# A change to a kernel

A Trainium2 kernel in Tile for eight cores. Each change is traced through the code before it is run; then its result is given, and at the end why.

## The inputs

From the reference program:

~~~python
kernel_name = 'mk_adaln_d1_jaxref_r8_edb1f9'
~~~

The reference program's inputs, by name, type and shape, before any split over the cores:

~~~text
L0_attn_x: bfloat16 [1, 2048, 256]
L0_attn_A_log: bfloat16 [256, 16]
L0_attn_D_param: bfloat16 [256]
L0_attn_x_proj_w: bfloat16 [160, 256]
L0_attn_dt_proj_w: bfloat16 [256, 128]
L0_attn_dt_proj_b: bfloat16 [256]
L0_ffn_gate_w: bfloat16 [704, 256]
L0_ffn_up_w: bfloat16 [704, 256]
L0_ffn_down_w: bfloat16 [256, 704]
L0_ffn_gate_s: bfloat16 [704]
L0_ffn_up_s: bfloat16 [704]
L0_ffn_down_s: bfloat16 [256]
L0_c: bfloat16 [1, 256]
L0_wmod: bfloat16 [256, 1536]
~~~

## The kernel

This version passes the check below.

~~~python
import numpy as np
import concourse.bass as bass
import concourse.tile as tile
from concourse import mybir
DT = mybir.dt
ALU = mybir.AluOpType
AF = mybir.ActivationFunctionType
AX = mybir.AxisListType
F32, BF = DT.float32, DT.bfloat16
NR = 88
EIGHT = ("core_a", "core_b", "hbm")
ALL = [list(range(8))]
def input_shard_spec():
    return {"L0_attn_x": (None, EIGHT, None), "L0_ffn_gate_w": (EIGHT, None), "L0_ffn_up_w": (EIGHT, None),
            "L0_ffn_down_w": (EIGHT, None), "L0_ffn_gate_s": (EIGHT,), "L0_ffn_up_s": (EIGHT,), "L0_ffn_down_s": (EIGHT,)}
def kernel(tc, ins, outs):
    nc = tc.nc
    V, S, P, T, Y = nc.vector, nc.scalar, nc.gpsimd, nc.tensor, nc.sync
    out = outs[0]
    x = ins["L0_attn_x"][0]
    mask_tab = nc.inline_tensor(np.tril(np.ones((8, 8), np.float32), -1), name="mask_tab")
    pid = nc.sync.partition_id()
    with tc.sbuf_pool(name="sb", bufs=1) as sb, tc.psum_pool(name="ps", bufs=1) as ps, \
            tc.tile_pool(name="dr", bufs=1, space=bass.MemoryType.DRAM) as dr:
        def t(shape, dt, name):
            return sb.tile(shape, dt, name=name)
        everyS = t([128, 8, 2], F32, "everyS")
        everyH = [t([128, 8, 16], F32, "everyH%d" % h) for h in range(2)]
        full = [t([128, 8, 256], BF, "full%d" % j) for j in range(2)]
        everyW = t([128, 8, 576], BF, "everyW")
        shared = [everyW[:], everyS[:], everyH[0][:], everyH[1][:], full[0][:], full[1][:]]
        eng = mybir.EngineType
        with tc.manual_schedule(engines={eng.PE, eng.DVE, eng.Activation, eng.Pool, eng.SP}):
            xt = t([128, 2, 256], BF, "xt")
            wmod = t([128, 2, 1536], BF, "wmod")
            ccol = t([128, 2], BF, "ccol")
            dtw = t([128, 2, 128], BF, "dtw")
            xpw = t([128, 256], BF, "xpw")
            bcw = t([32, 256], BF, "bcw")
            alog = t([128, 2, 16], BF, "alog")
            dtb = t([1, 256], BF, "dtb")
            dpar = t([128, 2], BF, "dpar")
            mask = t([128, 8], F32, "mask")
            sc = t([NR, 2], BF, "sc")
            dns = t([32, 1], BF, "dns")
            wn = t([NR, 2, 256], BF, "wn")
            dwn = t([32, 8, 96], BF, "dwn")
            wmg = t([128, 2, 128], BF, "wmg")
            sendW = t([128, 576], BF, "sendW")
            ident = t([128, 128], BF, "ident")
            zeros = t([128, 512], BF, "zeros")
            ones = t([1, 256], BF, "ones")
            mhalf = t([128, 2], F32, "mhalf")
            dumi = t([1, 1], F32, "dumi")
            dumo = t([1, 8], F32, "dumo")
            apr = [t([128, 16, 128], F32, "apr%d" % h) for h in range(2)]
            hs = [t([128, 16, 128], BF, "hs%d" % h) for h in range(2)]
            E = [t([128, 16, 130], BF, "E%d" % h) for h in range(2)]
            wa = [t([128, 16, 128], BF, "wa%d" % h) for h in range(2)]
            qq = [t([128, 16, 128], BF, "qq%d" % h) for h in range(2)]
            ae = [t([128, 16, 128], BF, "ae%d" % h) for h in range(2)]
            G = [t([128, 16, 128], BF, "G%d" % h) for h in range(2)]
            ch = [[t([128, 16, 128], BF, "ch%d%d" % (h, j)) for j in range(2)] for h in range(2)]
            ec = [[t([128, 16, 128], BF, "ec%d%d" % (h, j)) for j in range(2)] for h in range(2)]
            sendH = [t([128, 16], F32, "sendH%d" % h) for h in range(2)]
            hc = [t([128, 16], F32, "hc%d" % h) for h in range(2)]
            hw = [t([128, 16, 8], F32, "hw%d" % h) for h in range(2)]
            dH = [t([128, 16, 128], BF, "dH%d" % h) for h in range(2)]
            W = t([128, 2, 16, 8], F32, "W")
            py = [ps.tile([128, 256], F32, name="py%d" % j, tag="py%d" % j, bufs=1) for j in range(2)]
            def pa():
                return ps.tile([128, 512], F32, name="pa", tag="pa", bufs=3)
            def pb():
                return ps.tile([128, 512], F32, name="pb", tag="pb", bufs=2)
            def pm():
                return ps.tile([128, 512], F32, name="pm", tag="pm", bufs=1)
            def fl(ap):
                return ap.rearrange("p a b -> p (a b)")
            def diag(out_ap, col, n):
                P.affine_select(out=out_ap, in_=col.unsqueeze(2).to_broadcast([128, n, 128]), compare_op=ALU.is_equal,
                                fill=0.0, base=0, pattern=[[0, n], [-1, 128]], channel_multiplier=1)
            V.memset(wmg[:], 0.0)
            V.memset(dwn[:, :, 88:96], 0.0)
            wmv = ins["L0_wmod"].rearrange("(k p) n -> p k n", p=128)
            Y.dma_start(out=xt[:], in_=x.rearrange("(p two) d -> p two d", two=2))
            S.dma_start(out=dtw[:], in_=ins["L0_attn_dt_proj_w"].rearrange("(k p) r -> p k r", p=128))
            P.dma_start(out=alog[:], in_=ins["L0_attn_A_log"].rearrange("(k p) n -> p k n", p=128))
            Y.dma_start(out=ccol[:], in_=ins["L0_c"].rearrange("o (k p) -> p (o k)", p=128))
            Y.dma_start(out=xpw[:], in_=ins["L0_attn_x_proj_w"][0:128, :])
            Y.dma_start(out=wmod[:, :, 0:512], in_=wmv[:, :, 0:512])
            Y.dma_start(out=bcw[:], in_=ins["L0_attn_x_proj_w"][128:160, :])
            Y.dma_start(out=dtb[:], in_=ins["L0_attn_dt_proj_b"][:].unsqueeze(0))
            Y.dma_start(out=wmod[:, :, 512:1280], in_=wmv[:, :, 512:1280])
            Y.dma_start(out=dpar[:], in_=ins["L0_attn_D_param"].rearrange("(k p) -> p k", p=128))
            Y.dma_start(out=dns[:], in_=ins["L0_ffn_down_s"].rearrange("(p o) -> p o", o=1))
            for j, nm in enumerate(("gate", "up")):
                Y.dma_start(out=sc[:, j:j + 1], in_=ins["L0_ffn_%s_s" % nm].rearrange("(p o) -> p o", o=1))
            Y.dma_start(out=wmg[:, :, 0:32], in_=wmv[:, :, bass.ds(pid * 32 + 1280, 32)])
            Y.dma_start(out=mask[:], in_=mask_tab[bass.ds(pid, 1), :].to_broadcast([128, 8]))
            V.memset(ident[:], 0.0)
            V.memset(zeros[:], 0.0)
            V.memset(mhalf[:], -0.5)
            V.memset(dumi[:], 0.0)
            V.memset(ones[:], 1.0)
            S.activation(out=dumo[:, 0:1], in_=dumi[:], func=AF.Exp)
            P.affine_select(out=ident[:], in_=ident[:], compare_op=ALU.not_equal, fill=1.0, base=0,
                            pattern=[[-1, 128]], channel_multiplier=1)
            for h in range(2):
                P.memset(apr[h][:, :, 0:1], 0.0)
                P.memset(E[h][:, :, 0:1], 1.0)
                P.memset(ch[h][0][:, :, 0:1], 0.0)
            def warm(k):
                for _ in range(k):
                    p = pm()
                    T.matmul(p[:], zeros[:, 0:128], zeros[:], start=True, stop=True)
            for j in range(2):
                T.matmul(py[j][:], zeros[:, 0:128], zeros[:, 0:256], start=True, stop=False, skip_group_check=True)
            warm(3)
            st = t([128, 2, 6], F32, "st")
            mv = t([128, 2, 2], F32, "mv")
            ve = t([128, 2], F32, "ve")
            rs = t([128, 2], F32, "rs")
            xn = t([128, 2, 256], BF, "xn")
            sg = t([128, 2], F32, "sg")
            cs = t([128, 2], BF, "cs")
            mod = t([128, 6, 2], F32, "mod")
            Aexp = t([128, 2, 16], F32, "Aexp")
            An = t([128, 2, 16], BF, "An")
            dA = [t([128, 16, 128], BF, "dA%d" % h) for h in range(2)]
            def modul(lo, hi, c):
                p = pa()
                for m in range(lo, hi):
                    for h in range(2):
                        for k in range(2):
                            c0 = m * 256 + h * 128
                            T.matmul(p[:, m * 2 + h:m * 2 + h + 1], wmg[:, k, :] if m == 5 else wmod[:, k, c0:c0 + 128], cs[:, k:k + 1],
                                     start=(k == 0), stop=(k == 1))
                return p
            def modev(p, lo, hi, c):
                V.tensor_copy(out=mod[:, lo:hi, :].rearrange("p a b -> p (a b)"), in_=p[:, lo * 2:hi * 2])
                V.tensor_scalar(out=mod[:, c, :], in0=mod[:, c, :], scalar1=1.0, scalar2=None, op0=ALU.add)
            for j in range(2):
                V.bn_stats(out=st[:, j, :], in_=xt[:, j, :])
            for j in range(2):
                V.bn_aggr(out=mv[:, j, :], in_=st[:, j, :])
            V.tensor_scalar(out=ve[:], in0=mv[:, :, 1], scalar1=1e-5, scalar2=None, op0=ALU.add)
            P.tensor_tensor(out=rs[:], in0=ve[:], in1=mhalf[:], op=ALU.pow)
            S.activation(out=sg[:], in_=ccol[:], func=AF.Exp, scale=-1.0)
            V.tensor_scalar(out=sg[:], in0=sg[:], scalar1=1.0, scalar2=None, op0=ALU.add)
            V.reciprocal(out=sg[:], in_=sg[:])
            V.tensor_tensor(out=cs[:], in0=sg[:], in1=ccol[:], op=ALU.mult)
            for j in range(2):
                V.tensor_scalar(out=xn[:, j, :], in0=xt[:, j, :], scalar1=mv[:, j, 0:1], scalar2=rs[:, j:j + 1],
                                op0=ALU.subtract, op1=ALU.mult)
            dtwT = t([128, 256], BF, "dtwT")
            pw = ps.tile([128, 2, 128], BF, name="pw", tag="pb", bufs=2)
            for k in range(2):
                T.transpose(pw[:, k, :], dtw[:, k, :], ident[:])
            S.copy(out=dtwT[:], in_=fl(pw[:]))
            warm(1)
            S.activation(out=Aexp[:], in_=alog[:], func=AF.Exp)
            V.tensor_scalar(out=An[:], in0=Aexp[:], scalar1=-1.0, scalar2=None, op0=ALU.mult)
            diag(dA[0][:], An[:, 0, :], 16)
            w2 = t([128, 2, 256], BF, "w2")
            pq = pb()
            for k in range(2):
                T.matmul(pq[:, k * 256:(k + 1) * 256], xpw[:, k * 128:(k + 1) * 128], dtwT[:], start=True, stop=True)
            S.copy(out=fl(w2[:]), in_=pq[:])
            S.activation(out=dumo[:, 1:2], in_=Aexp[0:1, 0, 0:1], func=AF.Softplus)
            modev(modul(0, 2, 1), 0, 2, 1)
            wbc = t([128, 2, 32], BF, "wbc")
            pw2 = ps.tile([128, 2, 32], BF, name="pw2", tag="pb", bufs=2)
            for k in range(2):
                T.transpose(pw2[:, k, :], bcw[:, k * 128:(k + 1) * 128], ident[0:32, 0:32])
            dx = t([128, 2, 256], BF, "dx")
            dxt = t([128, 2, 256], BF, "dxt")
            dsum = t([128, 2, 128], BF, "dsum")
            Sb = t([128, 2, 128], BF, "Sb")
            sendS = t([128, 2], F32, "sendS")
            cbm = t([128, 16], F32, "cbm")
            cb = t([128, 1], F32, "cb")
            dcb = t([128, 128], BF, "dcb")
            dD = t([128, 2, 128], BF, "dD")
            gt = t([128, 2, 2], F32, "gt")
            gm = t([128, 2, 2], F32, "gm")
            dsf = t([32, 1], F32, "dsf")
            ddn = t([32, 32], BF, "ddn")
            z = t([128, 2, 128], BF, "z")
            dga = t([128, 2, 128], BF, "dga")
            mga = t([128, 2, 8], F32, "mga")
            dpg = t([128, 2], F32, "dpg")
            dsc = t([NR, 2, 96], BF, "dsc")
            Sm = t([128, 2, 8], F32, "Sm")
            Sp = t([128, 2, 8], F32, "Sp")
            px = ps.tile([128, 2, 256], BF, name="px", tag="pa", bufs=3)
            for j in range(2):
                for h in range(2):
                    T.transpose(px[:, h, j * 128:(j + 1) * 128], xn[:, j, h * 128:(h + 1) * 128], ident[:])
            pd = pb()
            for h in range(2):
                T.matmul(pd[:, h * 256:(h + 1) * 256], dtb[:, h * 128:(h + 1) * 128], ones[:], start=(h == 0), stop=False, skip_group_check=True)
            pmo = modul(2, 6, 4)
            hT = t([128, 2, 256], BF, "hT")
            V.tensor_scalar(out=hT[:, 0, :], in0=px[:, 0, :], scalar1=mod[:, 1, 0:1], scalar2=mod[:, 0, 0:1],
                            op0=ALU.mult, op1=ALU.add)
            V.tensor_scalar(out=hT[:, 1, :], in0=px[:, 1, :], scalar1=mod[:, 1, 1:2], scalar2=mod[:, 0, 1:2],
                            op0=ALU.mult, op1=ALU.add)
            V.tensor_copy(out=wbc[:], in_=pw2[:])
            pbt = pm()
            for j in range(2):
                for k in range(2):
                    T.matmul(pbt[:, j * 32:(j + 1) * 32], hT[:, k, j * 128:(j + 1) * 128], wbc[:, k, :],
                             start=(k == 0), stop=(k == 1))
            bct = t([128, 2, 32], BF, "bct")
            V.tensor_copy(out=fl(bct[:]), in_=pbt[:, 0:64])
            modev(pmo, 2, 6, 4)
            V.tensor_scalar(out=gt[:], in0=mod[:].rearrange("p (a three) h -> p a three h", three=3)[:, :, 2, :], scalar1=0.0, scalar2=2.0, op0=ALU.is_ge, op1=ALU.mult)
            V.scalar_tensor_tensor(out=gm[:], in0=mod[:].rearrange("p (a three) h -> p a three h", three=3)[:, :, 2, :], scalar=-1.0, in1=mod[:].rearrange("p (a three) h -> p a three h", three=3)[:, :, 2, :], op0=ALU.mult, op1=ALU.max)
            V.tensor_tensor(out=cbm[:], in0=bct[:, 0, 0:16], in1=bct[:, 0, 16:32], op=ALU.mult)
            V.tensor_scalar(out=gm[:], in0=gm[:], scalar1=0.25, scalar2=None, op0=ALU.max)
            V.tensor_reduce(out=cb[:], in_=cbm[:], op=ALU.add, axis=AX.X)
            V.scalar_tensor_tensor(out=gt[:], in0=gt[:], scalar=-1.0, in1=gm[:], op0=ALU.add, op1=ALU.mult)
            for k in range(2):
                for h in range(2):
                    T.matmul(pd[:, h * 256:(h + 1) * 256], w2[:, k, h * 128:(h + 1) * 128], hT[:, k, :], start=False, stop=(k == 1), skip_group_check=True)
            dl = t([128, 2, 256], BF, "dl")
            S.activation(out=fl(dl[:]), in_=pd[:], func=AF.Softplus)
            S.activation(out=dumo[:, 2:3], in_=dl[0:1, 0, 0:1], func=AF.Exp)
            pcc = pb()
            for k in range(2):
                T.matmul(pcc[0:16, 0:256], wbc[:, k, 16:32], hT[:, k, :], start=(k == 0), stop=(k == 1))
            cc16 = t([16, 256], BF, "cc16")
            M = [t([128, 16, 128], BF, "M%d" % j) for j in range(2)]
            for q, j in ((0, 1), (0, 0), (1, 1)):
                diag(M[j][:, q * 8:q * 8 + 8, :], bct[:, j, q * 8:q * 8 + 8], 8)
            with tc.collective(replica_groups=ALL, shared_outs=shared, sems=6) as cc:
                def bcast(i, dst, srcap, acq):
                    cc.remote_dma_broadcast_einops(dst, srcap, remote_sem=cc.sems[i], repeat="R p f -> S p R f")
                    cc.wait_inc(cc.sems[i], 16, acquire=[acq])
                def A1(g):
                    h, ns = g // 4, slice((g % 4) * 4, (g % 4) * 4 + 4)
                    pe = pa()
                    T.matmul(pe[:], dl[:, h, 128:256], fl(dA[h][:, ns, :]), start=True, stop=True)
                    S.activation(out=fl(wa[h][:, ns, :]), in_=pe[:], func=AF.Exp)
                def A2(g):
                    h, ns = g // 4, slice((g % 4) * 4, (g % 4) * 4 + 4)
                    pe = pa()
                    for n in range(4):
                        T.matmul(pe[:, n * 128:(n + 1) * 128], dA[h][:, (g % 4) * 4 + n, :], dsum[:, h, :], start=True, stop=True)
                    S.activation(out=apr[h][:, ns, 1:128], in_=pe[:].rearrange("p (n k) -> p n k", n=4)[:, :, 1:128], func=AF.Exp)
                def Q(g):
                    h, ns = g // 4, slice((g % 4) * 4, (g % 4) * 4 + 4)
                    V.tensor_tensor(out=qq[h][:, ns, :], in0=wa[h][:, ns, :],
                                    in1=dxt[:, 0:1, h * 128:(h + 1) * 128].to_broadcast([128, 4, 128]), op=ALU.mult)
                pps = {}
                def PP(g):
                    h, ns = g // 4, slice((g % 4) * 4, (g % 4) * 4 + 4)
                    pp = pps[g] = pb()
                    T.matmul(pp[:], dxt[:, 1, h * 128:(h + 1) * 128], fl(M[1][:, ns, :]), start=True, stop=False, skip_group_check=True)
                    for n in range(4):
                        m = (g % 4) * 4 + n
                        T.matmul(pp[:, n * 128:(n + 1) * 128], qq[h][:, m, :], M[0][:, m, :], start=False, stop=(n == 3), skip_group_check=True)
                def SC(g):
                    h, ns = g // 4, slice((g % 4) * 4, (g % 4) * 4 + 4)
                    V.tensor_tensor_scan(out=fl(hs[h][:, ns, :]), data0=fl(apr[h][:, ns, :]), data1=pps[g][:],
                                         initial=0.0, op0=ALU.mult, op1=ALU.add)
                def P2x(g, rhs, o):
                    pe = pa()
                    for n in range(4):
                        T.matmul(pe[:, n * 128:(n + 1) * 128], dA[g // 4][:, (g % 4) * 4 + n, :], rhs, start=True, stop=True)
                    S.activation(out=o, in_=pe[:].rearrange("p (n k) -> p n k", n=4), func=AF.Exp)
                def P2a(g):
                    h, ns = g // 4, slice((g % 4) * 4, (g % 4) * 4 + 4)
                    P2x(g, dl[:, h, 0:128], ae[h][:, ns, :])
                def P2b(g):
                    h, ns = g // 4, slice((g % 4) * 4, (g % 4) * 4 + 4)
                    P2x(g, Sb[:, h, :], E[h][:, ns, 1:129])
                def mul(e, o, a, b, n0, n1):
                    e.tensor_tensor(out=o[:, n0:n1, :], in0=a[:, n0:n1, :], in1=b[:, n0:n1, :], op=ALU.mult)
                CR = t([128, 16, 256], BF, "CR")
                Co, Ce = CR[:, :, 128:256], CR[:, :, 0:128]
                def mG(e, h, n0, n1):
                    mul(e, G[h], ae[h], Ce, n0, n1)
                def mEC(e, h, j, n0, n1):
                    if j:
                        mul(e, ec[h][1], E[h][:, :, 1:129], Co, n0, n1)
                    else:
                        mul(e, ec[h][0], E[h][:, :, 0:128], G[h], n0, n1)
                def mCH(e, h, j, n0, n1):
                    if j:
                        mul(e, ch[h][1], hs[h], Co, n0, n1)
                    else:
                        mul(e, ch[h][0][:, :, 1:128], hs[h][:, :, 0:127], G[h][:, :, 1:128], n0, n1)
                def carry(h):
                    V.tensor_tensor(out=hw[h][:], in0=W[:, h], in1=everyH[h][:].rearrange("p j n -> p n j"), op=ALU.mult)
                    V.tensor_reduce(out=hc[h][:], in_=hw[h][:], op=ALU.add, axis=AX.X)
                V.tensor_copy(out=cc16[:], in_=pcc[0:16, 0:256])
                cdr = dr.tile([16, 256], BF, name="cdr")
                Y.dma_start(out=cdr[:], in_=cc16[:])
                Y.dma_start(out=CR[:], in_=cdr[:].unsqueeze(0).to_broadcast([128, 16, 256]))
                for j, nm in enumerate(("gate", "up")):
                    Y.dma_start(out=wn[:, j, :], in_=ins["L0_ffn_%s_w" % nm][:, :])
                Y.dma_start(out=dwn[:, :, 0:88], in_=ins["L0_ffn_down_w"].rearrange("p (r c) -> p r c", r=8))
                V.tensor_tensor(out=dx[:], in0=dl[:], in1=hT[:], op=ALU.mult)
                V.tensor_tensor(out=dsum[:], in0=dl[:, :, 0:128], in1=dl[:, :, 128:256], op=ALU.add)
                def SB(h):
                    V.tensor_tensor_scan(out=Sb[:, h, :], data0=dsum[:, h, :], data1=zeros[:, 0:128], initial=0.0, op0=ALU.add, op1=ALU.add)
                SB(0)
                A1(0)
                pdx = ps.tile([128, 2, 256], BF, name="pdx", tag="pm", bufs=1)
                for j in range(2):
                    for h in range(2):
                        T.transpose(pdx[:, j, h * 128:(h + 1) * 128], dx[:, h, j * 128:(j + 1) * 128], ident[:])
                V.tensor_copy(out=dxt[:], in_=pdx[:])
                SB(1)
                V.tensor_copy(out=sendS[:], in_=Sb[:, :, 127])
                bcast(0, everyS[:], sendS[:], everyS[:])
                diag(M[0][:, 8:16, :], bct[:, 0, 8:16], 8)
                diag(dA[1][:], An[:, 1, :], 16)
                A2(0)
                A1(1)
                A2(1)
                A1(2)
                Q(0)
                V.tensor_tensor(out=dsf[:], in0=gt[0:32, 1, 0:1], in1=dns[:], op=ALU.mult)
                for j in range(2):
                    V.tensor_scalar(out=dsc[:, j, :], in0=ident[0:NR, 0:96], scalar1=sc[:, j:j + 1], scalar2=None, op0=ALU.mult)
                V.tensor_scalar(out=ddn[:], in0=ident[0:32, 0:32], scalar1=dsf[:], scalar2=None, op0=ALU.mult)
                V.tensor_tensor(out=dpg[:], in0=gt[:, 0, :], in1=dpar[:], op=ALU.mult)
                V.tensor_scalar(out=dcb[:], in0=ident[:], scalar1=cb[:], scalar2=None, op0=ALU.mult)
                diag(dga[:], gt[:, 0, :], 2)
                diag(dD[:], dpg[:], 2)
                Q(1)
                PP(0)
                A2(2)
                A1(3)
                SC(0)
                PP(1)
                A2(3)
                Q(2)
                SC(1)
                P2a(0)
                P2b(0)
                PP(2)
                A1(4)
                A2(4)
                Q(3)
                SC(2)
                P2a(1)
                PP(3)
                P2b(1)
                V.tensor_tensor(out=Sm[:], in0=everyS[:].rearrange("p j h -> p h j"), in1=mask[:].unsqueeze(1).to_broadcast([128, 2, 8]), op=ALU.mult)
                for h in range(2):
                    V.tensor_scalar(out=mga[:, h, :], in0=mask[:], scalar1=gt[:, 0, h:h + 1], scalar2=None, op0=ALU.mult)
                    V.tensor_tensor_scan(out=Sp[:, h, :], data0=Sm[:, h, :], data1=zeros[:, 0:8], initial=0.0, op0=ALU.add, op1=ALU.add)
                Q(4)
                for h in range(2):
                    V.tensor_scalar(out=Sp[:, h, :], in0=Sp[:, h, :], scalar1=-1.0, scalar2=Sp[:, h, 7:8], op0=ALU.mult, op1=ALU.add)
                for h in range(2):
                    P.tensor_tensor(out=W[:, h], in0=An[:, h, :].unsqueeze(2).to_broadcast([128, 16, 8]),
                                    in1=Sp[:, h, :].unsqueeze(1).to_broadcast([128, 16, 8]), op=ALU.mult)
                mG(P, 0, 0, 4)
                SC(3)
                V.tensor_copy(out=sendH[0][:], in_=hs[0][:, :, 127])
                bcast(1, everyH[0][:], sendH[0][:], everyH[0][:])
                mG(P, 0, 4, 8)
                A1(5)
                A2(5)
                PP(4)
                P2a(2)
                P2b(2)
                S.activation(out=W[:], in_=W[:], func=AF.Exp)
                for h in range(2):
                    P.tensor_tensor(out=W[:, h], in0=W[:, h], in1=mga[:, h:h + 1, :].to_broadcast([128, 16, 8]), op=ALU.mult)
                mG(P, 0, 8, 12)
                Q(5)
                SC(4)
                A1(6)
                PP(5)
                A2(6)
                P2a(3)
                P2b(3)
                mG(P, 0, 12, 16)
                mEC(P, 0, 1, 0, 8)
                Q(6)
                SC(5)
                PP(6)
                A1(7)
                A2(7)
                P2a(4)
                P2b(4)
                pw3 = pm()
                for j in range(2):
                    for k in range(2):
                        c0 = (j * 2 + k) * 96
                        T.matmul(pw3[:, c0:c0 + 96], wn[:, j, k * 128:(k + 1) * 128], dsc[:, j, :], start=True, stop=True)
                svw = sendW[:].rearrange("p (c q) -> p c q", c=16)
                S.copy(out=svw[:, :, 0:24].rearrange("p c (jk a) -> p jk c a", a=6), in_=pw3[:, 0:384].rearrange("p (jk c a) -> p jk c a", jk=4, c=16))
                pw4 = pm()
                for a in range(6):
                    T.matmul(pw4[:, a * 32:a * 32 + 32], fl(dwn[:])[:, a::6], ddn[:], start=True, stop=True)
                S.copy(out=svw[:, :, 24:36].rearrange("p c (a e) -> p a c e", a=6), in_=pw4[:, 0:192].rearrange("p (a c e) -> p a c e", a=6, c=16))
                Q(7)
                SC(6)
                PP(7)
                carry(0)
                SC(7)
                V.tensor_copy(out=sendH[1][:], in_=hs[1][:, :, 127])
                bcast(2, everyH[1][:], sendH[1][:], everyH[1][:])
                bcast(5, everyW[:], sendW[:], everyW[:])
                diag(dH[0][:], hc[0][:], 16)
                mEC(P, 0, 1, 8, 16)
                pz = pm()
                for h in range(2):
                    T.matmul(pz[:, h * 128:(h + 1) * 128], dxt[:, 0, h * 128:(h + 1) * 128], dcb[:], start=True, stop=True)
                P2a(5)
                P2b(5)
                P2a(6)
                P2b(6)
                S.copy(out=fl(z[:]), in_=pz[:, 0:256])
                P2a(7)
                P2b(7)
                for j in range(2):
                    for h in range(2):
                        T.matmul(py[j][:, h * 128:(h + 1) * 128], hT[:, h, j * 128:(j + 1) * 128], dD[:, h, :], start=False, stop=False, skip_group_check=True)
                for h in range(2):
                    T.matmul(py[0][:, h * 128:(h + 1) * 128], z[:, h, :], dga[:, h, :], start=False, stop=False, skip_group_check=True)
                for j in range(2):
                    T.matmul(py[j][:], ident[:], xt[:, j, :], start=False, stop=False, skip_group_check=True)
                def ysum(h, j, a, rhs, last=False):
                    for n in range(16):
                        T.matmul(py[j][:, h * 128:(h + 1) * 128], a[:, n, :], rhs[:, h, :] if rhs is dga else rhs[:, n, :], start=False,
                                 stop=(last and n == 15), skip_group_check=True)
                mCH(V, 1, 1, 0, 16)
                mCH(V, 0, 1, 0, 16)
                ysum(1, 1, ch[1][1], dga)
                mEC(V, 1, 1, 0, 16)
                ysum(0, 1, ch[0][1], dga)
                carry(1)
                diag(dH[1][:, 8:16, :], hc[1][:, 8:16], 8)
                for n in range(8):
                    if n < 4:
                        V.tensor_scalar(out=dH[1][:, n, :], in0=ident[:], scalar1=hc[1][:, n:n + 1], scalar2=None, op0=ALU.mult)
                    else:
                        S.activation(out=dH[1][:, n, :], in_=ident[:], func=AF.Copy, scale=hc[1][:, n:n + 1])
                mCH(V, 0, 0, 0, 16)
                ysum(0, 1, ec[0][1], dH[0])
                mG(P, 1, 0, 4)
                mG(P, 1, 4, 8)
                ysum(1, 1, ec[1][1], dH[1], True)
                S.activation(out=dumo[:, 3:4], in_=dH[1][0:1, 7, 0:1], func=AF.Silu)
                mEC(V, 0, 0, 0, 16)
                ysum(0, 0, ch[0][0], dga)
                x1 = t([128, 2, 256], F32, "x1")
                st2 = t([128, 2, 6], F32, "st2")
                mv2 = t([128, 2, 2], F32, "mv2")
                rs2 = t([128, 2], F32, "rs2")
                xn2 = [[t([128, 128], BF, "xn2%d%d" % (j, h)) for h in range(2)] for j in range(2)]
                h2 = [[t([128, 128], BF, "h2%d%d" % (j, h)) for h in range(2)] for j in range(2)]
                sil = t([128, 2, 6, 128], BF, "sil")
                hd = t([128, 2, 6, 128], BF, "hd")
                res = t([128, 2, 256], BF, "res")
                ov = out[0].rearrange("(r p two) d -> p r two d", r=8, two=2)
                def x1stat(j):
                    V.bn_stats(out=st2[:, j, :], in_=py[j][:])
                    V.bn_aggr(out=mv2[:, j, :], in_=st2[:, j, :])
                    V.tensor_scalar(out=rs2[:, j:j + 1], in0=mv2[:, j, 1:2], scalar1=1e-5, scalar2=None, op0=ALU.add)
                    P.tensor_tensor(out=rs2[:, j:j + 1], in0=rs2[:, j:j + 1], in1=mhalf[:, 0:1], op=ALU.pow)
                def xnorm(j):
                    for h in range(2):
                        V.tensor_scalar(out=xn2[j][h][:], in0=py[j][:, h * 128:(h + 1) * 128], scalar1=mv2[:, j, 0:1], scalar2=rs2[:, j:j + 1],
                                        op0=ALU.subtract, op1=ALU.mult)
                    pt = [ps.tile([128, 128], BF, name="pt%d" % h, tag=tg, bufs=b) for h, (tg, b) in enumerate((("pb", 2), ("pm", 1)))]
                    for h in range(2):
                        T.transpose(pt[h][:], xn2[j][h][:], ident[:])
                    S.activation(out=h2[j][0][:], in_=pt[0][:], func=AF.Identity, scale=mod[:, 4, 0:1], bias=mod[:, 3, 0:1])
                    V.tensor_scalar(out=h2[j][1][:], in0=pt[1][:], scalar1=mod[:, 4, 1:2], scalar2=mod[:, 3, 1:2],
                                    op0=ALU.mult, op1=ALU.add)
                def x1copy(j):
                    S.copy(out=x1[:, j, :], in_=py[j][:])
                pgs = {}
                def GU(j, a):
                    pg = pgs[j, a] = pa()
                    for g_, nm in enumerate(("gate", "up")):
                        for it in range(a, a + 2):
                            c0 = (g_ * 2 + it - a) * 128
                            for k in range(2):
                                T.matmul(pg[:, c0:c0 + 128], fl(everyW[:])[:, (g_ * 2 + k) * 6 + it::36], h2[j][k][:], start=(k == 0), stop=(k == 1))
                    S.activation(out=fl(sil[:, j, a:a + 2, :]), in_=pg[:, 0:256], func=AF.Silu)
                def HD(j, a):
                    V.tensor_tensor(out=fl(hd[:, j, a:a + 2, :]), in0=fl(sil[:, j, a:a + 2, :]), in1=pgs[j, a][:, 256:512], op=ALU.mult)
                pos = {}
                def DN(j, a, b):
                    if a == 0:
                        pos[j] = pb()
                    for it in range(a, b):
                        T.matmul(pos[j][:, 0:256].rearrange("p (rc e) -> p rc e", e=2), hd[:, j, it, :],
                                 everyW[:].rearrange("p r (c q) -> p (r c) q", q=36)[:, :, 24 + it * 2:26 + it * 2], start=(it == 0), stop=(it == 5))
                def FIN(j):
                    V.tensor_tensor(out=res[:, j, :], in0=pos[j][:, 0:256], in1=x1[:, j, :], op=ALU.add)
                    bcast(4 - j, full[j][:], res[:, j, :], full[j][:])
                    Y.dma_start(out=ov[:, :, j, :], in_=full[j][:])
                x1stat(1)
                mG(V, 1, 12, 16)
                mG(P, 1, 8, 12)
                ysum(0, 0, ec[0][0], dH[0])
                xnorm(1)
                mCH(V, 1, 0, 0, 16)
                GU(1, 0)
                x1copy(1)
                GU(1, 2)
                GU(1, 4)
                ysum(1, 0, ch[1][0], dga)
                HD(1, 0)
                HD(1, 2)
                mEC(V, 1, 0, 0, 16)
                ysum(1, 0, ec[1][0], dH[1], True)
                HD(1, 4)
                DN(1, 0, 6)
                x1stat(0)
                FIN(1)
                xnorm(0)
                x1copy(0)
                GU(0, 0)
                GU(0, 2)
                GU(0, 4)
                HD(0, 0)
                HD(0, 2)
                DN(0, 0, 4)
                HD(0, 4)
                DN(0, 4, 6)
                FIN(0)
~~~

## The check

Each version is built for the chip and then run in the instruction-level simulator with its race detector on. The run must end, and the outputs must be finite and agree with the reference within bounds. A version can fail by a data race, a semaphore race, a deadlock, NaN or inf, wrong values, a read of memory that it has not written, or a refusal by the build. The simulator fills memory that was never written with NaN and refuses most reads of bytes that still belong to an earlier tile. Tile gives a tile its slot at its first write; tiles of one tag take their slots in the order in which the code first writes them, while other ready work may be reordered; a deadlock over slots is found when the kernel is built.

## Change 1, to the kernel above

~~~diff
--- before.py
+++ after.py
@@ -109,10 +109,10 @@
                 P.memset(apr[h][:, :, 0:1], 0.0)
                 P.memset(E[h][:, :, 0:1], 1.0)
                 P.memset(ch[h][0][:, :, 0:1], 0.0)
-            def warm(k):
+            def warm(k, n=512):
                 for _ in range(k):
                     p = pm()
-                    T.matmul(p[:], zeros[:, 0:128], zeros[:], start=True, stop=True)
+                    T.matmul(p[:, 0:n], zeros[:, 0:128], zeros[:, 0:n], start=True, stop=True)
             for j in range(2):
                 T.matmul(py[j][:], zeros[:, 0:128], zeros[:, 0:256], start=True, stop=False, skip_group_check=True)
             warm(3)
@@ -124,11 +124,9 @@
             sg = t([128, 2], F32, "sg")
             cs = t([128, 2], BF, "cs")
             mod = t([128, 6, 2], F32, "mod")
-            Aexp = t([128, 2, 16], F32, "Aexp")
-            An = t([128, 2, 16], BF, "An")
+            Ap = t([128, 2, 16], BF, "Ap")
             dA = [t([128, 16, 128], BF, "dA%d" % h) for h in range(2)]
-            def modul(lo, hi, c):
-                p = pa()
+            def modul(lo, hi, p):
                 for m in range(lo, hi):
                     for h in range(2):
                         for k in range(2):
@@ -158,16 +156,18 @@
                 T.transpose(pw[:, k, :], dtw[:, k, :], ident[:])
             S.copy(out=dtwT[:], in_=fl(pw[:]))
             warm(1)
-            S.activation(out=Aexp[:], in_=alog[:], func=AF.Exp)
-            V.tensor_scalar(out=An[:], in0=Aexp[:], scalar1=-1.0, scalar2=None, op0=ALU.mult)
-            diag(dA[0][:], An[:, 0, :], 16)
+            warm(1, 192)
+            S.activation(out=Ap[:], in_=alog[:], func=AF.Exp)
+            diag(dA[0][:], Ap[:, 0, :], 16)
+            diag(dA[1][:, 0:4, :], Ap[:, 1, 0:4], 4)
             w2 = t([128, 2, 256], BF, "w2")
             pq = pb()
             for k in range(2):
                 T.matmul(pq[:, k * 256:(k + 1) * 256], xpw[:, k * 128:(k + 1) * 128], dtwT[:], start=True, stop=True)
             S.copy(out=fl(w2[:]), in_=pq[:])
-            S.activation(out=dumo[:, 1:2], in_=Aexp[0:1, 0, 0:1], func=AF.Softplus)
-            modev(modul(0, 2, 1), 0, 2, 1)
+            S.activation(out=dumo[:, 1:2], in_=Ap[0:1, 0, 0:1], func=AF.Softplus)
+            warm(1, 96)
+            modev(modul(0, 2, pa()), 0, 2, 1)
             wbc = t([128, 2, 32], BF, "wbc")
             pw2 = ps.tile([128, 2, 32], BF, name="pw2", tag="pb", bufs=2)
             for k in range(2):
@@ -199,39 +199,34 @@
             pd = pb()
             for h in range(2):
                 T.matmul(pd[:, h * 256:(h + 1) * 256], dtb[:, h * 128:(h + 1) * 128], ones[:], start=(h == 0), stop=False, skip_group_check=True)
-            pmo = modul(2, 6, 4)
+            warm(3)
             hT = t([128, 2, 256], BF, "hT")
             V.tensor_scalar(out=hT[:, 0, :], in0=px[:, 0, :], scalar1=mod[:, 1, 0:1], scalar2=mod[:, 0, 0:1],
                             op0=ALU.mult, op1=ALU.add)
             V.tensor_scalar(out=hT[:, 1, :], in0=px[:, 1, :], scalar1=mod[:, 1, 1:2], scalar2=mod[:, 0, 1:2],
                             op0=ALU.mult, op1=ALU.add)
             V.tensor_copy(out=wbc[:], in_=pw2[:])
+            for j in range(2):
+                V.tensor_scalar(out=dsc[:, j, :], in0=ident[0:NR, 0:96], scalar1=sc[:, j:j + 1], scalar2=None, op0=ALU.mult)
+            for k in range(2):
+                for h in range(2):
+                    T.matmul(pd[:, h * 256:(h + 1) * 256], w2[:, k, h * 128:(h + 1) * 128], hT[:, k, :], start=False, stop=(k == 1), skip_group_check=True)
             pbt = pm()
             for j in range(2):
                 for k in range(2):
                     T.matmul(pbt[:, j * 32:(j + 1) * 32], hT[:, k, j * 128:(j + 1) * 128], wbc[:, k, :],
                              start=(k == 0), stop=(k == 1))
             bct = t([128, 2, 32], BF, "bct")
+            pcc = pb()
+            for k in range(2):
+                T.matmul(pcc[0:16, 0:256], wbc[:, k, 16:32], hT[:, k, :], start=(k == 0), stop=(k == 1))
             V.tensor_copy(out=fl(bct[:]), in_=pbt[:, 0:64])
-            modev(pmo, 2, 6, 4)
-            V.tensor_scalar(out=gt[:], in0=mod[:].rearrange("p (a three) h -> p a three h", three=3)[:, :, 2, :], scalar1=0.0, scalar2=2.0, op0=ALU.is_ge, op1=ALU.mult)
-            V.scalar_tensor_tensor(out=gm[:], in0=mod[:].rearrange("p (a three) h -> p a three h", three=3)[:, :, 2, :], scalar=-1.0, in1=mod[:].rearrange("p (a three) h -> p a three h", three=3)[:, :, 2, :], op0=ALU.mult, op1=ALU.max)
-            V.tensor_tensor(out=cbm[:], in0=bct[:, 0, 0:16], in1=bct[:, 0, 16:32], op=ALU.mult)
-            V.tensor_scalar(out=gm[:], in0=gm[:], scalar1=0.25, scalar2=None, op0=ALU.max)
-            V.tensor_reduce(out=cb[:], in_=cbm[:], op=ALU.add, axis=AX.X)
-            V.scalar_tensor_tensor(out=gt[:], in0=gt[:], scalar=-1.0, in1=gm[:], op0=ALU.add, op1=ALU.mult)
-            for k in range(2):
-                for h in range(2):
-                    T.matmul(pd[:, h * 256:(h + 1) * 256], w2[:, k, h * 128:(h + 1) * 128], hT[:, k, :], start=False, stop=(k == 1), skip_group_check=True)
             dl = t([128, 2, 256], BF, "dl")
             S.activation(out=fl(dl[:]), in_=pd[:], func=AF.Softplus)
             S.activation(out=dumo[:, 2:3], in_=dl[0:1, 0, 0:1], func=AF.Exp)
-            pcc = pb()
-            for k in range(2):
-                T.matmul(pcc[0:16, 0:256], wbc[:, k, 16:32], hT[:, k, :], start=(k == 0), stop=(k == 1))
             cc16 = t([16, 256], BF, "cc16")
             M = [t([128, 16, 128], BF, "M%d" % j) for j in range(2)]
-            for q, j in ((0, 1), (0, 0), (1, 1)):
+            for q, j in ((0, 1), (0, 0)):
                 diag(M[j][:, q * 8:q * 8 + 8, :], bct[:, j, q * 8:q * 8 + 8], 8)
             with tc.collective(replica_groups=ALL, shared_outs=shared, sems=6) as cc:
                 def bcast(i, dst, srcap, acq):
@@ -241,13 +236,13 @@
                     h, ns = g // 4, slice((g % 4) * 4, (g % 4) * 4 + 4)
                     pe = pa()
                     T.matmul(pe[:], dl[:, h, 128:256], fl(dA[h][:, ns, :]), start=True, stop=True)
-                    S.activation(out=fl(wa[h][:, ns, :]), in_=pe[:], func=AF.Exp)
+                    S.activation(out=fl(wa[h][:, ns, :]), in_=pe[:], func=AF.Exp, scale=-1.0)
                 def A2(g):
                     h, ns = g // 4, slice((g % 4) * 4, (g % 4) * 4 + 4)
                     pe = pa()
                     for n in range(4):
                         T.matmul(pe[:, n * 128:(n + 1) * 128], dA[h][:, (g % 4) * 4 + n, :], dsum[:, h, :], start=True, stop=True)
-                    S.activation(out=apr[h][:, ns, 1:128], in_=pe[:].rearrange("p (n k) -> p n k", n=4)[:, :, 1:128], func=AF.Exp)
+                    S.activation(out=apr[h][:, ns, 1:128], in_=pe[:].rearrange("p (n k) -> p n k", n=4)[:, :, 1:128], func=AF.Exp, scale=-1.0)
                 def Q(g):
                     h, ns = g // 4, slice((g % 4) * 4, (g % 4) * 4 + 4)
                     V.tensor_tensor(out=qq[h][:, ns, :], in0=wa[h][:, ns, :],
@@ -268,7 +263,7 @@
                     pe = pa()
                     for n in range(4):
                         T.matmul(pe[:, n * 128:(n + 1) * 128], dA[g // 4][:, (g % 4) * 4 + n, :], rhs, start=True, stop=True)
-                    S.activation(out=o, in_=pe[:].rearrange("p (n k) -> p n k", n=4), func=AF.Exp)
+                    S.activation(out=o, in_=pe[:].rearrange("p (n k) -> p n k", n=4), func=AF.Exp, scale=-1.0)
                 def P2a(g):
                     h, ns = g // 4, slice((g % 4) * 4, (g % 4) * 4 + 4)
                     P2x(g, dl[:, h, 0:128], ae[h][:, ns, :])
@@ -305,59 +300,70 @@
                 V.tensor_tensor(out=dsum[:], in0=dl[:, :, 0:128], in1=dl[:, :, 128:256], op=ALU.add)
                 def SB(h):
                     V.tensor_tensor_scan(out=Sb[:, h, :], data0=dsum[:, h, :], data1=zeros[:, 0:128], initial=0.0, op0=ALU.add, op1=ALU.add)
+                V.tensor_tensor(out=cbm[:], in0=bct[:, 0, 0:16], in1=bct[:, 0, 16:32], op=ALU.mult)
                 SB(0)
+                V.tensor_reduce(out=cb[:], in_=cbm[:], op=ALU.add, axis=AX.X)
                 A1(0)
                 pdx = ps.tile([128, 2, 256], BF, name="pdx", tag="pm", bufs=1)
                 for j in range(2):
                     for h in range(2):
                         T.transpose(pdx[:, j, h * 128:(h + 1) * 128], dx[:, h, j * 128:(j + 1) * 128], ident[:])
+                SB(1)
                 V.tensor_copy(out=dxt[:], in_=pdx[:])
-                SB(1)
                 V.tensor_copy(out=sendS[:], in_=Sb[:, :, 127])
                 bcast(0, everyS[:], sendS[:], everyS[:])
+                diag(M[1][:, 8:16, :], bct[:, 1, 8:16], 8)
                 diag(M[0][:, 8:16, :], bct[:, 0, 8:16], 8)
-                diag(dA[1][:], An[:, 1, :], 16)
+                diag(dA[1][:, 4:8, :], Ap[:, 1, 4:8], 4)
+                diag(dA[1][:, 8:16, :], Ap[:, 1, 8:16], 8)
                 A2(0)
+                pmo = pm()
+                modul(2, 6, pmo)
                 A1(1)
+                V.tensor_copy(out=mod[:, 2:6, :].rearrange("p a b -> p (a b)"), in_=pmo[:, 4:12])
+                V.tensor_scalar(out=dcb[:], in0=ident[:], scalar1=cb[:], scalar2=None, op0=ALU.mult)
+                V.tensor_scalar(out=gt[:], in0=mod[:].rearrange("p (a three) h -> p a three h", three=3)[:, :, 2, :], scalar1=0.0, scalar2=2.0, op0=ALU.is_ge, op1=ALU.mult)
+                V.scalar_tensor_tensor(out=gm[:], in0=mod[:].rearrange("p (a three) h -> p a three h", three=3)[:, :, 2, :], scalar=-1.0, in1=mod[:].rearrange("p (a three) h -> p a three h", three=3)[:, :, 2, :], op0=ALU.mult, op1=ALU.max)
+                Q(0)
+                PP(0)
                 A2(1)
                 A1(2)
-                Q(0)
+                V.tensor_scalar(out=gm[:], in0=gm[:], scalar1=0.25, scalar2=None, op0=ALU.max)
+                V.tensor_scalar(out=mod[:, 4, :], in0=mod[:, 4, :], scalar1=1.0, scalar2=None, op0=ALU.add)
+                V.scalar_tensor_tensor(out=gt[:], in0=gt[:], scalar=-1.0, in1=gm[:], op0=ALU.add, op1=ALU.mult)
+                Q(1)
+                SC(0)
+                PP(1)
                 V.tensor_tensor(out=dsf[:], in0=gt[0:32, 1, 0:1], in1=dns[:], op=ALU.mult)
-                for j in range(2):
-                    V.tensor_scalar(out=dsc[:, j, :], in0=ident[0:NR, 0:96], scalar1=sc[:, j:j + 1], scalar2=None, op0=ALU.mult)
+                V.tensor_tensor(out=dpg[:], in0=gt[:, 0, :], in1=dpar[:], op=ALU.mult)
+                for h in range(2):
+                    V.tensor_scalar(out=mga[:, h, :], in0=mask[:], scalar1=gt[:, 0, h:h + 1], scalar2=None, op0=ALU.mult)
                 V.tensor_scalar(out=ddn[:], in0=ident[0:32, 0:32], scalar1=dsf[:], scalar2=None, op0=ALU.mult)
-                V.tensor_tensor(out=dpg[:], in0=gt[:, 0, :], in1=dpar[:], op=ALU.mult)
-                V.tensor_scalar(out=dcb[:], in0=ident[:], scalar1=cb[:], scalar2=None, op0=ALU.mult)
                 diag(dga[:], gt[:, 0, :], 2)
                 diag(dD[:], dpg[:], 2)
-                Q(1)
-                PP(0)
                 A2(2)
                 A1(3)
-                SC(0)
-                PP(1)
                 A2(3)
                 Q(2)
                 SC(1)
+                V.tensor_tensor(out=Sm[:], in0=everyS[:].rearrange("p j h -> p h j"), in1=mask[:].unsqueeze(1).to_broadcast([128, 2, 8]), op=ALU.mult)
                 P2a(0)
                 P2b(0)
                 PP(2)
                 A1(4)
                 A2(4)
                 Q(3)
+                for h in range(2):
+                    V.tensor_tensor_scan(out=Sp[:, h, :], data0=Sm[:, h, :], data1=zeros[:, 0:8], initial=0.0, op0=ALU.add, op1=ALU.add)
                 SC(2)
+                for h in range(2):
+                    V.tensor_scalar(out=Sp[:, h, :], in0=Sp[:, h, :], scalar1=-1.0, scalar2=Sp[:, h, 7:8], op0=ALU.mult, op1=ALU.add)
                 P2a(1)
                 PP(3)
                 P2b(1)
-                V.tensor_tensor(out=Sm[:], in0=everyS[:].rearrange("p j h -> p h j"), in1=mask[:].unsqueeze(1).to_broadcast([128, 2, 8]), op=ALU.mult)
-                for h in range(2):
-                    V.tensor_scalar(out=mga[:, h, :], in0=mask[:], scalar1=gt[:, 0, h:h + 1], scalar2=None, op0=ALU.mult)
-                    V.tensor_tensor_scan(out=Sp[:, h, :], data0=Sm[:, h, :], data1=zeros[:, 0:8], initial=0.0, op0=ALU.add, op1=ALU.add)
                 Q(4)
                 for h in range(2):
-                    V.tensor_scalar(out=Sp[:, h, :], in0=Sp[:, h, :], scalar1=-1.0, scalar2=Sp[:, h, 7:8], op0=ALU.mult, op1=ALU.add)
-                for h in range(2):
-                    P.tensor_tensor(out=W[:, h], in0=An[:, h, :].unsqueeze(2).to_broadcast([128, 16, 8]),
+                    P.tensor_tensor(out=W[:, h], in0=Ap[:, h, :].unsqueeze(2).to_broadcast([128, 16, 8]),
                                     in1=Sp[:, h, :].unsqueeze(1).to_broadcast([128, 16, 8]), op=ALU.mult)
                 mG(P, 0, 0, 4)
                 SC(3)
@@ -369,7 +375,7 @@
                 PP(4)
                 P2a(2)
                 P2b(2)
-                S.activation(out=W[:], in_=W[:], func=AF.Exp)
+                S.activation(out=W[:], in_=W[:], func=AF.Exp, scale=-1.0)
                 for h in range(2):
                     P.tensor_tensor(out=W[:, h], in0=W[:, h], in1=mga[:, h:h + 1, :].to_broadcast([128, 16, 8]), op=ALU.mult)
                 mG(P, 0, 8, 12)
@@ -389,17 +395,6 @@
                 A2(7)
                 P2a(4)
                 P2b(4)
-                pw3 = pm()
-                for j in range(2):
-                    for k in range(2):
-                        c0 = (j * 2 + k) * 96
-                        T.matmul(pw3[:, c0:c0 + 96], wn[:, j, k * 128:(k + 1) * 128], dsc[:, j, :], start=True, stop=True)
-                svw = sendW[:].rearrange("p (c q) -> p c q", c=16)
-                S.copy(out=svw[:, :, 0:24].rearrange("p c (jk a) -> p jk c a", a=6), in_=pw3[:, 0:384].rearrange("p (jk c a) -> p jk c a", jk=4, c=16))
-                pw4 = pm()
-                for a in range(6):
-                    T.matmul(pw4[:, a * 32:a * 32 + 32], fl(dwn[:])[:, a::6], ddn[:], start=True, stop=True)
-                S.copy(out=svw[:, :, 24:36].rearrange("p c (a e) -> p a c e", a=6), in_=pw4[:, 0:192].rearrange("p (a c e) -> p a c e", a=6, c=16))
                 Q(7)
                 SC(6)
                 PP(7)
@@ -407,19 +402,30 @@
                 SC(7)
                 V.tensor_copy(out=sendH[1][:], in_=hs[1][:, :, 127])
                 bcast(2, everyH[1][:], sendH[1][:], everyH[1][:])
-                bcast(5, everyW[:], sendW[:], everyW[:])
                 diag(dH[0][:], hc[0][:], 16)
-                mEC(P, 0, 1, 8, 16)
                 pz = pm()
                 for h in range(2):
                     T.matmul(pz[:, h * 128:(h + 1) * 128], dxt[:, 0, h * 128:(h + 1) * 128], dcb[:], start=True, stop=True)
                 P2a(5)
                 P2b(5)
+                pw3 = pb()
+                for j in range(2):
+                    for k in range(2):
+                        c0 = (j * 2 + k) * 96
+                        T.matmul(pw3[:, c0:c0 + 96], wn[:, j, k * 128:(k + 1) * 128], dsc[:, j, :], start=True, stop=True)
+                svw = sendW[:].rearrange("p (c q) -> p c q", c=16)
+                S.copy(out=svw[:, :, 0:24].rearrange("p c (jk a) -> p jk c a", a=6), in_=pw3[:, 0:384].rearrange("p (jk c a) -> p jk c a", jk=4, c=16))
+                pw4 = pb()
+                for a in range(6):
+                    T.matmul(pw4[:, a * 32:a * 32 + 32], fl(dwn[:])[:, a::6], ddn[:], start=True, stop=True)
+                S.copy(out=svw[:, :, 24:36].rearrange("p c (a e) -> p a c e", a=6), in_=pw4[:, 0:192].rearrange("p (a c e) -> p a c e", a=6, c=16))
                 P2a(6)
                 P2b(6)
                 S.copy(out=fl(z[:]), in_=pz[:, 0:256])
                 P2a(7)
                 P2b(7)
+                bcast(5, everyW[:], sendW[:], everyW[:])
+                mEC(P, 0, 1, 8, 16)
                 for j in range(2):
                     for h in range(2):
                         T.matmul(py[j][:, h * 128:(h + 1) * 128], hT[:, h, j * 128:(j + 1) * 128], dD[:, h, :], start=False, stop=False, skip_group_check=True)
~~~

### Trace

1. The hunks in diff order.
 - `warm(k, n=512)`: writes `p[:, 0:n]`, tag pm.
 - `Aexp`/`An` become one BF tile `Ap`; `modul` takes its PSUM tile as an argument.
 - `warm(1, 192)` and `warm(1, 96)` are added; `dA[1][:, 0:4]` is built early; `modul(0, 2, pa())`.
 - `pmo` leaves this place, replaced by `warm(3)`; `dsc` moves up; the `pd` accumulation goes before `pbt`; `pcc` goes before the `bct` copy; the gate arithmetic leaves; the early diag list loses M[1] 8:16.
 - `scale=-1.0` in A1, A2, P2x and on W.
 - In the collective: cbm/cb, SB(1), M[1] 8:16, dA[1] in two parts, `pmo = pm()`, gate arithmetic, PP(0)/SC(0)/PP(1), mga, Sm and Sp are re-placed.
 - `pw3`/`pw4` move from pm to pb, after P2b(5); `bcast(5)` and `mEC(P, 0, 1, 8, 16)` go after P2b(7).

2. Does every consumer of the old negative An get its sign back? Formerly An = -exp(alog) in BF; now Ap = exp(alog) in BF, the same magnitude after the same rounding. Ap enters dA[0], dA[1], W and the dummy Softplus. dA is read by A1, A2 and P2x only, and each one's Exp now has `scale=-1.0`. The Trainium skill's ScalarE page gives ACTIVATE as func(scale * in + bias), so the exponent is the old one. W is Ap*Sp, then `S.activation(out=W[:], in_=W[:], func=AF.Exp, scale=-1.0)`. No printed line still names An or Aexp: the dummy reads `Ap[0:1, 0, 0:1]`. Signs agree.

3. Is dA[1] wholly written before use? The pieces are 0:4, then 4:8 with `Ap[:, 1, 4:8]`, then 8:16: 4+4+8 = 16. A1(4) reads 0:4, A1(5) 4:8, A1(7) 12:16. All the diags come earlier in the code, so the dependencies exist. For M: 0:8 of both j are early, and 8:16 of both come after bcast(0). PP(0), PP(1) read 0:8; PP(2) reads 8:12, and it follows those diags. No slice is missing.

4. The warm calls: n=192 and n=96 give matching output and moving widths, within one 2 KiB bank and within zeros' 512 columns. Each pm tile is written only by TensorE and never read, so the next pm tile waits for nothing but TensorE. These are legal.

5. Tag pb, two slots, in the order of first writes: pw, pq, pw2, pd, pcc, PP(0), PP(1) and on. pw2 takes pw's slot after `S.copy(out=dtwT...)`; pd takes pq's after the w2 copy. pd stays open until Softplus. Does pcc, now written before Softplus, find a slot? It needs pw2's, freed by `V.tensor_copy(out=wbc[:], in_=pw2[:])`, which the code places before both the pd accumulation and pcc. That copy waits for nothing from pcc. PP(0) takes pd's slot after Softplus, and PP(1) takes pcc's after the cc16 copy; both releases are ahead of them. The pd bank keeps start only at h=0; the h=1 bias matmul finds cleared bits and overwrites, as the PSUM page states, and the later w2 products add. The warm matmuls between go to another bank.

6. Tag pm: warms, pbt, pdx, pmo, pz, pt. pbt is read by the bct copy. pdx is read by the dxt copy; pmo's first matmul waits for it. DVE before that copy runs cc16, dx, dsum, cbm, SB(0), the cb reduce, SB(1). Does any need PE work behind pmo? cc16 needs pcc, dx needs dl, and pdx's transposes follow A1(0); all precede pmo on TensorE. pmo is then read by `in_=pmo[:, 4:12]`: modul(2,6) writes columns m*2+h from 4 to 11, exactly eight, into mod[:, 2:6]. pz needs that copy, long past. No cycle here.

7. Tag pa, three slots: modul(0,2), px, A1(0), A2(0), A1(1), ... The first is freed by modev, px by the two hT operations, and the rest by their activations. pmo no longer holds one. S keeps up in issue order, so no wait points forward.

8. Moved gate arithmetic. Order on DVE: mod 2:6, dcb, gt = 2*(mod>=0), gm = max(-mod, mod); then Q(0), gm max 0.25, mod[4] += 1, gt = (gt-1)*gm. Does anything read gt between the two writes? dsf, dpg, mga, dga and dD all come after PP(1), behind the final write. ddn follows dsf, dD follows dpg. mod[4] is read first in xnorm; the old modev added 1 to it too, once. `cb` is reduced before `dcb`. Values equal the old ones. gt and gm are F32 and every new position keeps its old operands.

9. The PP/Q/SC loop. TensorE: A2(0), modul, A1(1), PP(0), A2(1), A1(2), PP(1), A2(2), A1(3), A2(3). DVE: mod copy, Q(0), Q(1), SC(0), Q(2), SC(1).
 - PP(0) waits for Q(0), which needs A1(0) and dxt.
 - Q(1) needs A1(1), ahead of PP(0).
 - SC(0) needs PP(0) and A2(0).
 - PP(1) needs Q(1); Q(2) needs A1(2), ahead of PP(1).
 - PP(2) needs SC(0)'s slot and Q(2).
 - Middle trip PP(4): SC(2) frees, Q(4) is ahead.
 - Last, PP(7): SC(5) frees and Q(7) is ahead.
Each wait points backward in the code.

10. Does the earlier read of everyS hang cores on each other? Sm follows SC(1) on DVE; everyS arrives by bcast(0), whose input sendS is written much earlier on DVE. Another core's sendS depends on nothing after its own bcast(0), so no cross-core cycle. Then come the Sp scans after Q(3), the suffix form after SC(2), and W on Pool after it: Sm, scan, scale, W in that order. mga is ready before W's multiplication.

11. pw3 and pw4 in pb. At that point the pb tiles are PP(6) and PP(7). pw3 needs SC(6), pw4 likely waits for SC(7). SC(7) stands behind carry(0), which needs everyH[0] and W; these come from bcast(1) and Pool operations already issued, with A2(7) and PP(7) earlier on TensorE. None needs pw4. TensorE stalls there but moves on. The later pb tiles, pt0 and DN's, wait for the two S.copy evacuations, which are ahead. pw3 reads `dsc`, now written before pbt from sc and ident; sc's DMA is issued at the start and depends on no compute. pw4 reads ddn and dwn as before. Widths 384 and 192 fit one bank; each start=True column group is a single matmul, so cleared bits hurt no sum.

12. bcast(5) after P2b(7): sendW's two S.copy parts fill q 0:24 and 24:36 of 36, sixteen times, so all 576 columns are written before it. The order of broadcasts remains 0, 1, 2, 5, 3, 4, with one use per semaphore. If its wait holds Pool, mEC(P) behind it is delayed until every core sends; sendW needs only S, TensorE and SC(7), and SC(7) needs bcast(1) only. diag dH[0] now stands before it and needs only carry(0). everyW's first reader is GU(1, 0), far later. The lowering of bcast is not printed.

13. Weighing: no missing writer, sign, slot or wait was found. The riskiest new access is pw4 in pb, which makes TensorE wait for SC(7); that wait is closed by SC(7) needing only PP(7) and the cross-core data of bcast(1). Next is pcc's slot beside the open pd, closed by the wbc copy standing before it. The hidden lowering of bcast is the residual doubt. The forecast is a pass.

Verdict before the run: it passes the check (chance of passing: 90 in 100).

### Result

The version passed the check.

## Why change 1 passed

A near version read memory that it had not written, or went out of bounds:

~~~text
concourse.bass_interp.WorkerFailure: Worker process crashed during simulation: 1 (exit code 1), 2 (exit code 1), 3 (exit code 1), 4 (exit code 1), 6 (exit code 1), 7 (exit code 1)
Worker 1 raised RuntimeError: Attempt to read data for sbuf tensor sendW_127 (id: 27) accessed memory that's uninitialized
(The other workers' errors are in this exception's `raised`, and on stderr.)
~~~

From that version to this one:

~~~diff
--- before.py
+++ after.py
@@ -404,6 +404,4 @@
                 bcast(2, everyH[1][:], sendH[1][:], everyH[1][:])
                 diag(dH[0][:], hc[0][:], 16)
-                bcast(5, everyW[:], sendW[:], everyW[:])
-                mEC(P, 0, 1, 8, 16)
                 pz = pm()
                 for h in range(2):
@@ -427,4 +425,6 @@
                 P2a(7)
                 P2b(7)
+                bcast(5, everyW[:], sendW[:], everyW[:])
+                mEC(P, 0, 1, 8, 16)
                 for j in range(2):
                     for h in range(2):
~~~

The fragile place is the send of `sendW`. This change moves `pw3`, `pw4` and the two `S.copy` operations that fill `sendW` from before `Q(7)` to after `P2b(5)`. The old `bcast(5, everyW[:], sendW[:], everyW[:])` stood above that new place, right after `bcast(2, ...)` and before `diag(dH[0][:], hc[0][:], 16)`.

The near version put it just behind that `diag`, still above the copies. Nothing earlier in its code writes `sendW`, so the broadcast has no earlier writer to wait for and reads never-written memory. The message names that tensor: `sbuf tensor sendW_127` "accessed memory that's uninitialized".

The passing version puts `bcast(5, ...)` and `mEC(P, 0, 1, 8, 16)` after `P2b(7)`, behind both copies. These fill q 0:24 and 24:36 of 36 in each of 16 groups, all 576 columns. The deciding rule comes from the code and the message: Tile orders a read after the writes that the code places before it, and a later write does not serve an earlier read.

The move costs no deadlock. `cc.wait_inc` executes nothing; this core's later accesses to `everyW` wait, and the first is in `GU(1, 0)`. Before this change the copies preceded `Q(7)`, which protected the early broadcast. What the near version would send on a chip is not run.

The trace in hindsight. Step 12 decided it: both `S.copy` parts precede `bcast(5)`. Step 13 still ranked `pw4` in pb as riskiest, above the send.

False in step 12: "sendW needs only S, TensorE and SC(7)"; `pw3` and `pw4` also read `wn` and `dwn` from DMAs and `dsc` and `ddn` from DVE. "SC(7) needs bcast(1) only" is false too: it reads `apr` from `A2(7)` and the tile of `PP(7)`.

False in step 13: "SC(7) needing only PP(7) and the cross-core data of bcast(1)" omits `apr`; bcast(1) enters only through `carry(0)` ahead of it on DVE.

The doubt "If its wait holds Pool" in step 12 was a guess about unprinted lowering; the wait holds no engine. False in step 7: "the rest by their activations" does not hold for the pa tiles of `GU`, whose columns 256:512 `HD` reads on DVE, so they are freed only after `HD`. The pass settles the slot doubts.

To carry over. When the operations that fill a send buffer are moved down in a Tile kernel, check that the broadcast reading it moves below the last of them, since an earlier read gets no dependency on a later write.
